# A change to a kernel

A Trainium2 kernel in Tile. Each change is traced through the code before it is run; then its result is given, and at the end why.

## The kernel

This version passes the check below.

~~~python
from contextlib import ExitStack
import concourse.bass as bass
import concourse.tile as tile
from concourse import mybir
from concourse.masks import make_identity
from concourse._compat import with_exitstack
F32 = mybir.dt.float32
AF = mybir.ActivationFunctionType
ALU = mybir.AluOpType
AX = mybir.AxisListType
PSUM = bass.MemoryType.PSUM
EPS = 1e-5
MAX_REL = 16
MASKED = -1e30
ORDER = (7, 1, 6, 0, 5, 3, 4, 2)
@with_exitstack
def tile_attn_ffn_block(
    ctx: ExitStack,
    tc: tile.TileContext,
    x: bass.AP,
    Wq: bass.AP,
    Wk: bass.AP,
    Wv: bass.AP,
    Wp: bass.AP,
    bp: bass.AP,
    rel_table: bass.AP,
    W_r: bass.AP,
    W_k: bass.AP,
    W_v: bass.AP,
    mu_r: bass.AP,
    mu_k: bass.AP,
    out: bass.AP,
):
    nc = tc.nc
    B, T, C = x.shape
    H, _, D = Wq.shape
    P = 128
    NT = T // P
    NC = C // P
    NPAIR = H // 2
    NCP = NT // 2
    CT = 2 * P
    HB = 512
    BW = P + MAX_REL
    WL = P - 1 + BW
    QD = 32
    NQ = P // QD
    QSCALE = D**-0.5
    assert (NT, NC) == (8, 2)
    const = ctx.enter_context(tc.tile_pool(name="const", bufs=1))
    ctx.enter_context(tc.manual_schedule())
    ident = const.tile([P, P], F32, name="ident")
    make_identity(nc, ident)
    wp_sb = const.tile([P, NPAIR, C], F32, name="wp_sb")
    wrT = const.tile([P, NC, C], F32, name="wrT")
    wkT = const.tile([P, NC, C], F32, name="wkT")
    wvT = const.tile([P, NC, C], F32, name="wvT")
    bp_bc = const.tile([P, C], F32, name="bp_bc")
    mu = const.tile([P, 2, NC], F32, name="mu")
    onem = const.tile([P, 2, NC], F32, name="onem")
    bm = const.tile([P, H, BW], F32, name="bm")
    mhalf = const.tile([P, 2], F32, name="mhalf")
    nc.gpsimd.memset(mhalf, -0.5)
    dram = ctx.enter_context(tc.tile_pool(name="dram", bufs=1, space=bass.MemoryType.DRAM))
    ps_l = ctx.enter_context(tc.tile_pool(name="ps_l", bufs=1, space=PSUM))
    ps_h = ctx.enter_context(tc.tile_pool(name="ps_h", bufs=1, space=PSUM))
    ps_m = ctx.enter_context(tc.tile_pool(name="ps_m", bufs=2, space=PSUM))
    small = ctx.enter_context(tc.tile_pool(name="small", bufs=4))
    ins = ctx.enter_context(tc.tile_pool(name="ins", bufs=2))
    acts = ctx.enter_context(tc.tile_pool(name="acts", bufs=2))
    def pm_tile(name):
        return ps_m.tile([P, HB], F32, tag="pm", name=name)
    def load_rows(b, c, what):
        t = ins.tile(
            [P, 2, C], F32, tag=what, name=f"{what}_{b}_{c}", bufs=2 if what == "xin" else 1
        )
        nc.sync.dma_start(
            t, x[b, c * CT : (c + 1) * CT, :].rearrange("(n p) c -> p n c", p=P)
        )
        return t
    def load_weights(pr):
        res = []
        for name, w in (("wq", Wq), ("wk", Wk)):
            t = ins.tile([P, NC, P], F32, tag=name, name=f"{name}_{pr}")
            for cc in range(NC):
                nc.sync.dma_start(
                    t[:, cc, :].rearrange("p (h d) -> p h d", d=D),
                    w[2 * pr : 2 * pr + 2, cc * P : (cc + 1) * P, :].rearrange("h p d -> p h d"),
                )
            res.append(t)
        t = ins.tile([P, 2, NC, D], F32, tag="wv", name=f"wv_{pr}")
        nc.sync.dma_start(
            t.rearrange("p h c d -> p (h c) d"),
            Wv[2 * pr : 2 * pr + 2].rearrange("h (c p) d -> p (h c) d", p=P),
        )
        res.append(t)
        return res
    def norm_stats(src, what):
        st = small.tile([P, 2, 6], F32, tag="st", name=f"st_{what}")
        mv = small.tile([P, 2, 2], F32, tag="mv", name=f"mv_{what}")
        for i in range(2):
            nc.vector.bn_stats(st[:, i, :], src[:, i, :])
            nc.vector.bn_aggr(mv[:, i, :], st[:, i, :])
        ve = small.tile([P, 2], F32, tag="ve", name=f"ve_{what}")
        nc.vector.tensor_scalar(ve, mv[:, :, 1], EPS, None, ALU.add)
        rs = small.tile([P, 2], F32, tag="rs", name=f"rs_{what}")
        nc.gpsimd.tensor_tensor(rs, ve, mhalf, ALU.pow)
        nb = small.tile([P, 2], F32, tag="nb", name=f"nb_{what}")
        nc.vector.scalar_tensor_tensor(nb, mv[:, :, 0], -1.0, rs, ALU.mult, ALU.mult)
        return rs, nb
    def normed(dst, src, rn):
        rs, nb = rn
        for i in range(2):
            nc.gpsimd.tensor_scalar(
                dst[:, i, :], src[:, i, :], rs[:, i : i + 1], nb[:, i : i + 1], ALU.mult, ALU.add
            )
    def turned(dst, src, what):
        pm = pm_tile(f"pm_t_{what}")
        pmv = pm.rearrange("p (c t) -> p c t", c=NC)
        for k in range(2):
            for cc in range(NC):
                nc.tensor.transpose(
                    pmv[:, cc, k * P : (k + 1) * P], src[:, k, cc * P : (cc + 1) * P], ident
                )
        nc.scalar.copy(dst, pmv)
    first_rows = [load_rows(0, c, "xin") for c in range(2)]
    first_w = load_weights(0)
    with tc.tile_pool(name="prep", bufs=1) as prep:
        tab = prep.tile([P, MAX_REL + 1, H], F32, name="tab")
        nc.scalar.dma_start(
            tab.rearrange("p k h -> p (k h)"),
            rel_table[0 : MAX_REL + 1, :].rearrange("k h -> (k h)").partition_broadcast(P),
        )
        raws = []
        for src in (W_r, W_k, W_v):
            raw = prep.tile([P, NC, C], F32, tag="raw", name="raw", bufs=3)
            nc.scalar.dma_start(raw, src.rearrange("(k p) c -> p k c", p=P))
            raws.append(raw)
        nc.scalar.dma_start(bp_bc, bp.partition_broadcast(P))
        for i, m in enumerate((mu_r, mu_k)):
            nc.scalar.dma_start(mu[:, i, :], m.rearrange("(k p) -> p k", p=P))
        line = prep.tile([P, H, WL], F32, name="line")
        nc.gpsimd.memset(line[:, :, 0:P], 0.0)
        nc.gpsimd.memset(line[:, :, P + MAX_REL : WL], MASKED)
        nc.vector.tensor_tensor(
            line[:, :, P : P + MAX_REL],
            tab[:, 1 : MAX_REL + 1, :].rearrange("p k h -> p h k"),
            tab[:, 0:1, :].rearrange("p k h -> p h k").to_broadcast([P, H, MAX_REL]),
            ALU.subtract,
        )
        skew = dram.tile([P, H * WL], F32, name="skew")
        nc.sync.dma_start(skew, line.rearrange("p h w -> p (h w)"))
        moved = bass.AP(
            tensor=skew.tensor,
            offset=skew.offset + P - 1,
            ap=[[H * WL - 1, P], [WL, H], [1, BW]],
        )
        nc.sync.dma_start(bm, moved)
        nc.vector.tensor_scalar(onem, mu, -1.0, 1.0, ALU.mult, ALU.add)
        for raw, dst, scale in zip(raws, (wrT, wkT, wvT), (1.0, 1.0, 0.5)):
            pm = pm_tile("pm_w")
            pmv = pm.rearrange("p (c t) -> p c t", c=NC)
            for cc in range(NC):
                for dd in range(NC):
                    nc.tensor.transpose(
                        pmv[:, cc, dd * P : (dd + 1) * P], raw[:, dd, cc * P : (cc + 1) * P], ident
                    )
            nc.scalar.mul(dst, pmv, scale)
    nc.sync.dma_start(wp_sb, Wp.rearrange("(k p) c -> p k c", p=P))
    turnp = ctx.enter_context(tc.tile_pool(name="turnp", bufs=1))
    turn_l = turnp.tile([P, NT, NQ, 2, 2, QD], F32, name="turn_l")
    nc.vector.memset(turn_l[:, NT - 1, :, 0, :, :], 0.0)
    def stages_in(b, halves):
        for c in range(NCP):
            box = {}
            def s0(c=c, box=box):
                box["x"] = first_rows[c] if b == 0 and c < 2 else load_rows(b, c, "xin")
            def s1(c=c, box=box):
                box["rn"] = norm_stats(box["x"], f"in_{b}_{c}")
            def s2(c=c, box=box):
                xn = acts.tile([P, 2, C], F32, tag="xn", name=f"xn_in_{b}_{c}")
                normed(xn, box["x"], box["rn"])
                box["xn"] = xn
            def s3(c=c, box=box):
                if c % 2 == 0:
                    halves.append(
                        acts.tile([P, NC, HB], F32, tag=f"xnT{c // 2}", name=f"xnT_{b}_{c // 2}")
                    )
                o = (c % 2) * CT
                turned(halves[c // 2][:, :, o : o + CT], box["xn"], f"in_{b}_{c}")
            yield from (s0, s1, s2, s3)
    def stages_out(b, c, oT, ys):
        box = {}
        def s0():
            box["x"] = load_rows(b, c, "xre")
            box["ao"] = acts.tile([P, 2, C], F32, tag="ao", name=f"ao_{b}_{c}")
        def mm(k):
            def go():
                pm = pm_tile(f"pm_p_{b}_{c}_{k}")
                for pr in range(NPAIR):
                    nc.tensor.matmul(
                        pm[:, :C],
                        oT[pr, c][:, k * P : (k + 1) * P],
                        wp_sb[:, pr, :],
                        start=(pr == 0),
                        stop=(pr == NPAIR - 1),
                    )
                nc.vector.tensor_tensor(box["ao"][:, k, :], pm[:, :C], bp_bc, ALU.add)
            return go
        def s3():
            box["rn"] = norm_stats(box["ao"], f"ao_{b}_{c}")
        def s4():
            y = acts.tile([P, 2, C], F32, tag=f"y{c}", name=f"y_{b}_{c}", bufs=1)
            normed(y, box["ao"], box["rn"])
            nc.gpsimd.tensor_tensor(y, y, box["x"], ALU.add)
            ys[c] = y
        return [s0, mm(0), mm(1), s3, s4]
    def stages_ffn(b, c, ys, carry):
        box = {}
        def s0():
            box["rn"] = norm_stats(ys[c], f"y_{b}_{c}")
        def s1():
            box["yn"] = acts.tile([P, 2, C], F32, tag="xn", name=f"yn_{b}_{c}")
            normed(box["yn"], ys[c], box["rn"])
        def s2():
            ynT = acts.tile([P, NC, CT + 1], F32, tag="ynT", name=f"ynT_{b}_{c}", bufs=1)
            if c == 0:
                nc.gpsimd.memset(ynT[:, :, 0], 0.0)
            else:
                nc.gpsimd.tensor_copy(ynT[:, :, 0], carry[0])
            turned(ynT[:, :, 1 : CT + 1], box["yn"], f"y_{b}_{c}")
            if c + 1 < NCP:
                carry[:] = [small.tile([P, NC], F32, tag="carry", name=f"carry_{b}_{c}")]
                nc.gpsimd.tensor_copy(carry[0], ynT[:, :, CT])
            box["ynT"] = ynT
        def mix(w, name):
            def go():
                ynT = box["ynT"]
                t = acts.tile([P, NC, CT], F32, tag=name, name=f"{name}_{b}_{c}", bufs=1)
                for cc in range(NC):
                    nc.scalar.mul(t[:, cc, :], ynT[:, cc, 0:CT], onem[:, w, cc : cc + 1])
                    nc.vector.scalar_tensor_tensor(
                        t[:, cc, :],
                        ynT[:, cc, 1 : CT + 1],
                        mu[:, w, cc : cc + 1],
                        t[:, cc, :],
                        ALU.mult,
                        ALU.add,
                    )
                box[name] = t
            return go
        def keys():
            pm = pm_tile(f"pm_k_{b}_{c}")
            pmv = pm.rearrange("p (k f) -> p k f", k=2)
            for dd in range(NC):
                for cc in range(NC):
                    nc.tensor.matmul(
                        pmv[:, dd, :],
                        wkT[:, cc, dd * P : (dd + 1) * P],
                        box["xk"][:, cc, :],
                        start=(cc == 0),
                        stop=(cc == NC - 1),
                    )
            ka = acts.tile([P, NC, CT], F32, tag="ka", name=f"ka_{b}_{c}", bufs=1)
            nc.scalar.activation(ka, pmv, AF.Relu)
            nc.gpsimd.tensor_tensor(ka, ka, ka, ALU.mult)
            box["ka"] = ka
        def second(lhs, w, what):
            pm = pm_tile(f"pm_{what}_{b}_{c}")
            pmv = pm.rearrange("p (k f) -> p k f", k=2)
            for kk in range(2):
                for cc in range(NC):
                    nc.tensor.matmul(
                        pmv[:, kk, :],
                        lhs[:, cc, kk * P : (kk + 1) * P],
                        w[:, cc, :],
                        start=(cc == 0),
                        stop=(cc == NC - 1),
                    )
            return pmv
        def gate():
            r = acts.tile([P, 2, C], F32, tag="r", name=f"r_{b}_{c}", bufs=1)
            nc.scalar.activation(r, second(box["xr"], wrT, "r"), AF.Tanh, scale=0.5)
            box["r"] = r
        def values():
            f = acts.tile([P, 2, C], F32, tag="ao", name=f"f_{b}_{c}")
            nc.vector.scalar_tensor_tensor(
                f, box["r"], 1.0, second(box["ka"], wvT, "v"), ALU.add, ALU.mult
            )
            box["f"] = f
        def s8():
            box["rn2"] = norm_stats(box["f"], f"f_{b}_{c}")
        def s9():
            f = box["f"]
            normed(f, f, box["rn2"])
            nc.gpsimd.tensor_tensor(f, f, ys[c], ALU.add)
            nc.sync.dma_start(
                out[b, c * CT : (c + 1) * CT, :].rearrange("(n p) c -> p n c", p=P), f
            )
        return [s0, s1, s2, mix(1, "xk"), mix(0, "xr"), keys, gate, values, s8, s9]
    def project(b, pr, name, w, g, half, dst, scale):
        pm = pm_tile(f"pm_{name}_{b}_{pr}_{g}")
        for cc in range(NC):
            nc.tensor.matmul(
                pm, w[:, cc, :], half[:, cc, :], start=(cc == 0), stop=(cc == NC - 1)
            )
        nc.scalar.mul(dst[:, g * HB : (g + 1) * HB], pm, scale)
    def project_v(b, pr, w, g, half, v):
        pm = pm_tile(f"pm_v_{b}_{pr}_{g}")
        pmv = pm.rearrange("p (k f) -> p k f", f=P)
        for k in range(NT // 2):
            for cc in range(NC):
                nc.tensor.matmul(
                    pmv[:, k, :],
                    half[:, cc, k * P : (k + 1) * P],
                    w[:, :, cc, :],
                    start=(cc == 0),
                    stop=(cc == NC - 1),
                )
        nc.scalar.copy(v[:, g * NT // 2 : (g + 1) * NT // 2, :], pmv)
    def scores(st, tb):
        n = (tb + 1) * P
        pool, size, tag = (ps_l, T, "sl") if n > HB else (ps_h, HB, "sh")
        s = pool.tile([P, 2, size], F32, tag=tag, name=f"s_{st['what']}_{tb}")
        for c0 in range(0, n, HB):
            c1 = min(n, c0 + HB)
            for hh in range(2):
                rows = slice(hh * D, (hh + 1) * D)
                nc.tensor.matmul(
                    s[:, hh, c0:c1],
                    st["q"][rows, tb * P : (tb + 1) * P],
                    st["k"][rows, c0:c1],
                    start=True,
                    stop=True,
                )
        return s
    def attend(st, k, o):
        pm = pm_tile(f"pm_o_{st['what']}_{k}")
        d = st["d"][k]
        long = 2 * k + 2 > NT // 2
        for jt in range(2 * k + 2):
            for hh in range(2):
                rows = slice(hh * D, (hh + 1) * D)
                if not long:
                    t0 = 0 if jt <= 2 * k else 1
                    dst = pm[rows, t0 * P : CT].rearrange("p (t j) -> p t j", j=P)
                    src = d[:, jt, t0:2, hh, :]
                elif jt <= 2 * k:
                    dst = pm[rows, :CT].rearrange("p (g j) -> p g j", j=QD)
                    src = d[:, jt, :, :, hh, :].rearrange("p q t j -> p (q t) j")
                else:
                    dst = pm[rows, :CT].rearrange("p (q t j) -> p q t j", t=2, j=QD)[:, :, 1, :]
                    src = d[:, jt, :, 1, hh, :]
                nc.tensor.matmul(
                    dst,
                    st["v"][:, jt, rows],
                    src,
                    start=(jt == 0),
                    stop=(jt == 2 * k + 1),
                )
        if long:
            nc.scalar.copy(
                o.rearrange("p (t q j) -> p t q j", t=2, j=QD),
                pm[:, :CT].rearrange("p (q t j) -> p t q j", t=2, j=QD),
            )
        else:
            nc.scalar.copy(o, pm[:, :CT])
    units = [(b, pr) for b in range(B) for pr in range(NPAIR)]
    NU = len(units)
    xnT = {b: [] for b in range(B)}
    oT = {b: {} for b in range(B)}
    ys = {b: {} for b in range(B)}
    state = {}
    weights = {0: first_w}
    def unit(u):
        if u not in state:
            b, pr = units[u]
            state[u] = {
                "what": f"{b}_{pr}",
                "q": acts.tile([P, T], F32, tag="q", name=f"q_{b}_{pr}"),
                "k": acts.tile([P, T], F32, tag="k", name=f"k_{b}_{pr}"),
                "v": acts.tile([P, NT, P], F32, tag="v", name=f"v_{b}_{pr}"),
                "d": {},
            }
        return state[u]
    def do_qk(u, name, g):
        if u < NU:
            b, pr = units[u]
            i, scale = {"q": (0, QSCALE), "k": (1, 1.0)}[name]
            project(b, pr, name, weights[u][i], g, xnT[b][g], unit(u)[name], scale)
    def do_v(u, g):
        b, pr = units[u]
        project_v(b, pr, weights[u][2], g, xnT[b][g], unit(u)["v"])
    def do_av(u, k):
        if u >= 0:
            b, pr = units[u]
            o = acts.tile([P, CT], F32, tag=f"oT{k}", name=f"oT_{b}_{pr}_{k}", bufs=NPAIR + 1)
            attend(state[u], k, o)
            oT[b][pr, k] = o
    def soft_a(u, tb, s):
        n = (tb + 1) * P
        w = min(n, BW)
        pr = units[u][1]
        nc.vector.tensor_tensor(
            s[:, :, n - w : n], s[:, :, n - w : n], bm[:, 2 * pr : 2 * pr + 2, BW - w :], ALU.add
        )
        nmax = small.tile([P, 2], F32, tag="nmax", name=f"nmax_{u}_{tb}")
        nc.vector.tensor_reduce(nmax, s[:, :, :n], AX.X, ALU.max, negate=True)
        tot = small.tile([P, 2], F32, tag="tot", name=f"tot_{u}_{tb}")
        return {"u": u, "tb": tb, "s": s, "nmax": nmax, "tot": tot, "p": []}
    def soft_exp(z, hh):
        n = (z["tb"] + 1) * P
        size, tag = (T, "pl") if n > HB else (HB, "ph")
        p = acts.tile([P, size], F32, tag=tag, name=f"p_{z['u']}_{z['tb']}_{hh}", bufs=3)
        nc.scalar.activation(
            p[:, :n],
            z["s"][:, hh, :n],
            AF.Exp,
            bias=z["nmax"][:, hh : hh + 1],
            scale=1.0,
            accum_out=z["tot"][:, hh : hh + 1],
        )
        z["p"].append(p)
    def soft_scale(z):
        n = (z["tb"] + 1) * P
        rcp = small.tile([P, 2], F32, tag="rcp", name=f"rcp_{z['u']}_{z['tb']}")
        nc.vector.reciprocal(rcp, z["tot"])
        for hh in range(2):
            p = z["p"][hh]
            nc.gpsimd.tensor_scalar(
                p[:, :n], p[:, :n], rcp[:, hh : hh + 1], 1.0, ALU.mult, ALU.mult
            )
    def turn_long(z, hh):
        tb = z["tb"]
        n = (tb + 1) * P
        nc.vector.transpose(
            turn_l[:, : tb + 1, :, tb % 2, hh, :].rearrange("p a r j -> p (a r) j"),
            z["p"][hh][:, :n].rearrange("p (a j) -> p a j", j=QD),
        )
    def shuffle(u, k):
        nj = 2 * k + 2
        d = turnp.tile([P, NT, NQ, 2, 2, QD], F32, tag="dl", name=f"d_{u}_{k}")
        for r in range(NQ):
            for q in range(NQ):
                nc.sync.dma_start(
                    d[r * QD : (r + 1) * QD, :nj, q, :, :, :].rearrange("p a t h j -> p a (t h j)"),
                    turn_l[q * QD : (q + 1) * QD, :nj, r, :, :, :].rearrange(
                        "p a t h j -> p a (t h j)"
                    ),
                )
        state[u]["d"][k] = d
    def turn_short(z):
        tb, u = z["tb"], z["u"]
        k, m = tb // 2, tb + 1
        if tb % 2:
            state[u]["d"][k] = turnp.tile(
                [P, NT // 2, 2, 2, P], F32, tag="dh", name=f"d_{u}_{k}"
            )
        d = state[u]["d"][k]
        both = 2 * m * P <= HB
        for hh in range(2):
            if hh == 0 or not both:
                pm = pm_tile(f"pm_x_{u}_{tb}_{hh}")
                pmv = pm.rearrange("p (a j) -> p a j", j=P)
            o = hh * m if both else 0
            for j in range(m):
                nc.tensor.transpose(pmv[:, o + j, :], z["p"][hh][:, j * P : (j + 1) * P], ident)
            if not both:
                nc.scalar.copy(d[:, :m, tb % 2, hh, :], pmv[:, :m, :])
        if both:
            nc.scalar.copy(
                d[:, :m, tb % 2, :, :], pmv[:, : 2 * m, :].rearrange("p (h a) j -> p a h j", h=2)
            )
    steps = [(u, tb) for u in range(NU) for tb in ORDER]
    def run_all(stages):
        for s in stages:
            s()
    run_all(stages_in(0, xnT[0]))
    for name in "kq":
        for g in range(2):
            do_qk(0, name, g)
    out_q, ffn_q, in_q, carry = [], [], [], []
    started = [False] * B
    live = {}
    live[0] = scores(unit(0), ORDER[0])
    soft = {}
    for i in range(len(steps) + 2):
        u, it = divmod(i, NT)
        b = min(u, NU - 1) // NPAIR
        pr = u % NPAIR
        if i + 1 < len(steps):
            nu, ntb = steps[i + 1]
            live[i + 1] = scores(unit(nu), ntb)
        fill = []
        if it == 0 and u < NU:
            fill = [lambda: do_v(u, 0)]
            if u + 1 < NU:
                weights[u + 1] = load_weights(units[u + 1][1])
            if pr == 0 and b + 1 < B:
                in_q = list(stages_in(b + 1, xnT[b + 1]))
        elif it == 1 and u < NU:
            fill = [lambda: do_v(u, 1)]
        elif it == 2:
            fill = [lambda: do_av(u - 1, 2)]
        elif it == 3:
            fill = [lambda: do_av(u - 1, 1)]
        elif it == 4:
            fill = [lambda: do_qk(u + 1, "k", 0), lambda: do_qk(u + 1, "q", 1)]
        elif it == 5:
            fill = [lambda: do_qk(u + 1, "k", 1)]
        elif it == 6:
            fill = [lambda: do_av(u, 3), lambda: do_qk(u + 1, "q", 0)]
        elif it == 7:
            fill = [lambda: do_av(u, 0)]
        if fill:
            fill[0]()
        if i < len(steps):
            soft[i] = soft_a(*steps[i], live.pop(i))
            soft_exp(soft[i], 0)
        for f in fill[1:]:
            f()
        if i < len(steps):
            soft_exp(soft[i], 1)
        if 0 <= i - 1 < len(steps):
            soft_scale(soft[i - 1])
        if i - 2 >= 0:
            z = soft.pop(i - 2)
            if z["tb"] >= NT // 2:
                for hh in range(2):
                    turn_long(z, hh)
                if z["tb"] % 2 == 0:
                    shuffle(z["u"], z["tb"] // 2)
            else:
                turn_short(z)
        done = None
        if it in (6, 7) and pr == NPAIR - 1 and u < NU:
            done = (b, 3 if it == 6 else 0)
        elif it in (2, 3) and pr == 0 and u > 0 and u < NU:
            done = (b - 1, 2 if it == 2 else 1)
        if ffn_q and it != 6:
            ffn_q.pop(0)()
        if out_q:
            out_q.pop(0)()
            if 0 in ys[turn_of] and not ffn_q and not started[turn_of]:
                started[turn_of] = True
                for c in range(NCP):
                    ffn_q += stages_ffn(turn_of, c, ys[turn_of], carry)
        if done:
            turn_of = done[0]
            out_q += stages_out(*done, oT[done[0]], ys[done[0]])
        if in_q and it % 2 == 1:
            in_q.pop(0)()
        if u < NU and it == 3 and pr == NPAIR - 1:
            run_all(in_q)
            in_q = []
    run_all(out_q)
    b = B - 1
    for k in (2, 1):
        do_av(NU - 1, k)
    for k in (2, 1):
        run_all(stages_out(b, k, oT[b], ys[b]))
    for c in [] if started[b] else range(NCP):
        run_all(stages_ffn(b, c, ys[b], carry))
    run_all(ffn_q)
_INS = [
    "L0_attn_x",
    "L0_attn_Wq",
    "L0_attn_Wk",
    "L0_attn_Wv",
    "L0_attn_Wp",
    "L0_attn_bp",
    "L0_attn_rel_table",
    "L0_ffn_W_r",
    "L0_ffn_W_k",
    "L0_ffn_W_v",
    "L0_ffn_mu_r",
    "L0_ffn_mu_k",
]
_OUTS = [((8, 1024, 256), "float32")]
def kernel(**inputs):
    import numpy as _np
    import concourse.bacc as _bacc
    import concourse.tile as _tile
    from concourse import mybir as _mybir
    from concourse.bass_utils import run_bass_kernel_spmd as _run
    nc = _bacc.Bacc("TRN2", target_bir_lowering=False, num_devices=1)
    arrays, args = {}, []
    for name in _INS:
        a = _np.ascontiguousarray(inputs[name])
        arrays[f"in_{name}_dram"] = a
        args.append(nc.dram_tensor(f"in_{name}_dram", a.shape, _mybir.dt.from_np(a.dtype), kind="ExternalInput").ap())
    for i, (shape, dtype) in enumerate(_OUTS):
        dt = _mybir.dt.from_np(_np.dtype(dtype))
        args.append(nc.dram_tensor(f"out_{i}_dram", shape, dt, kind="ExternalOutput").ap())
    with _tile.TileContext(nc) as tc:
        tile_attn_ffn_block(tc, *args)
    r = _run(nc, [arrays], core_ids=[0])
    got = tuple(r.results[0][f"out_{i}_dram"] for i in range(len(_OUTS)))
    return got[0]
~~~

## The check

Each version is built for the chip and then run in the instruction-level simulator with its race detector on. The run must end, and the outputs must be finite and agree with the reference within bounds. A version can fail by a data race, a semaphore race, a deadlock, NaN or inf, wrong values, a read of memory that it has not written, or a refusal by the build. The simulator fills memory that was never written with NaN and refuses most reads of bytes that still belong to an earlier tile. Tile gives a tile its slot at its first write; tiles of one tag take their slots in the order in which the code first writes them, while other ready work may be reordered; a deadlock over slots is found when the kernel is built.

## Change 1, to the kernel above

~~~diff
--- before.py
+++ after.py
@@ -78,38 +78,42 @@
             t, x[b, c * CT : (c + 1) * CT, :].rearrange("(n p) c -> p n c", p=P)
         )
         return t
-    def load_weights(pr):
+    def load_wqk(pr):
         res = []
         for name, w in (("wq", Wq), ("wk", Wk)):
-            t = ins.tile([P, NC, P], F32, tag=name, name=f"{name}_{pr}")
+            t = ins.tile([P, NC, P], F32, tag=name, name=f"{name}_{pr}", bufs=1)
             for cc in range(NC):
                 nc.sync.dma_start(
                     t[:, cc, :].rearrange("p (h d) -> p h d", d=D),
                     w[2 * pr : 2 * pr + 2, cc * P : (cc + 1) * P, :].rearrange("h p d -> p h d"),
                 )
             res.append(t)
-        t = ins.tile([P, 2, NC, D], F32, tag="wv", name=f"wv_{pr}")
+        return res
+    def load_wv(pr):
+        t = ins.tile([P, 2, NC, D], F32, tag="wv", name=f"wv_{pr}", bufs=1)
         nc.sync.dma_start(
             t.rearrange("p h c d -> p (h c) d"),
             Wv[2 * pr : 2 * pr + 2].rearrange("h (c p) d -> p (h c) d", p=P),
         )
-        res.append(t)
-        return res
+        return [t]
     def norm_stats(src, what):
         st = small.tile([P, 2, 6], F32, tag="st", name=f"st_{what}")
         mv = small.tile([P, 2, 2], F32, tag="mv", name=f"mv_{what}")
         for i in range(2):
             nc.vector.bn_stats(st[:, i, :], src[:, i, :])
+        for i in range(2):
             nc.vector.bn_aggr(mv[:, i, :], st[:, i, :])
         ve = small.tile([P, 2], F32, tag="ve", name=f"ve_{what}")
         nc.vector.tensor_scalar(ve, mv[:, :, 1], EPS, None, ALU.add)
+        nm = small.tile([P, 2], F32, tag="nm", name=f"nm_{what}")
+        nc.vector.tensor_scalar(nm, mv[:, :, 0], -1.0, None, ALU.mult)
+        return ve, nm
+    def normed(dst, src, rn, what):
+        ve, nm = rn
         rs = small.tile([P, 2], F32, tag="rs", name=f"rs_{what}")
         nc.gpsimd.tensor_tensor(rs, ve, mhalf, ALU.pow)
         nb = small.tile([P, 2], F32, tag="nb", name=f"nb_{what}")
-        nc.vector.scalar_tensor_tensor(nb, mv[:, :, 0], -1.0, rs, ALU.mult, ALU.mult)
-        return rs, nb
-    def normed(dst, src, rn):
-        rs, nb = rn
+        nc.gpsimd.tensor_tensor(nb, nm, rs, ALU.mult)
         for i in range(2):
             nc.gpsimd.tensor_scalar(
                 dst[:, i, :], src[:, i, :], rs[:, i : i + 1], nb[:, i : i + 1], ALU.mult, ALU.add
@@ -123,105 +127,60 @@
                     pmv[:, cc, k * P : (k + 1) * P], src[:, k, cc * P : (cc + 1) * P], ident
                 )
         nc.scalar.copy(dst, pmv)
-    first_rows = [load_rows(0, c, "xin") for c in range(2)]
-    first_w = load_weights(0)
-    with tc.tile_pool(name="prep", bufs=1) as prep:
-        tab = prep.tile([P, MAX_REL + 1, H], F32, name="tab")
-        nc.scalar.dma_start(
-            tab.rearrange("p k h -> p (k h)"),
-            rel_table[0 : MAX_REL + 1, :].rearrange("k h -> (k h)").partition_broadcast(P),
-        )
-        raws = []
-        for src in (W_r, W_k, W_v):
-            raw = prep.tile([P, NC, C], F32, tag="raw", name="raw", bufs=3)
-            nc.scalar.dma_start(raw, src.rearrange("(k p) c -> p k c", p=P))
-            raws.append(raw)
-        nc.scalar.dma_start(bp_bc, bp.partition_broadcast(P))
-        for i, m in enumerate((mu_r, mu_k)):
-            nc.scalar.dma_start(mu[:, i, :], m.rearrange("(k p) -> p k", p=P))
-        line = prep.tile([P, H, WL], F32, name="line")
-        nc.gpsimd.memset(line[:, :, 0:P], 0.0)
-        nc.gpsimd.memset(line[:, :, P + MAX_REL : WL], MASKED)
-        nc.vector.tensor_tensor(
-            line[:, :, P : P + MAX_REL],
-            tab[:, 1 : MAX_REL + 1, :].rearrange("p k h -> p h k"),
-            tab[:, 0:1, :].rearrange("p k h -> p h k").to_broadcast([P, H, MAX_REL]),
-            ALU.subtract,
-        )
-        skew = dram.tile([P, H * WL], F32, name="skew")
-        nc.sync.dma_start(skew, line.rearrange("p h w -> p (h w)"))
-        moved = bass.AP(
-            tensor=skew.tensor,
-            offset=skew.offset + P - 1,
-            ap=[[H * WL - 1, P], [WL, H], [1, BW]],
-        )
-        nc.sync.dma_start(bm, moved)
-        nc.vector.tensor_scalar(onem, mu, -1.0, 1.0, ALU.mult, ALU.add)
-        for raw, dst, scale in zip(raws, (wrT, wkT, wvT), (1.0, 1.0, 0.5)):
-            pm = pm_tile("pm_w")
-            pmv = pm.rearrange("p (c t) -> p c t", c=NC)
-            for cc in range(NC):
-                for dd in range(NC):
-                    nc.tensor.transpose(
-                        pmv[:, cc, dd * P : (dd + 1) * P], raw[:, dd, cc * P : (cc + 1) * P], ident
-                    )
-            nc.scalar.mul(dst, pmv, scale)
-    nc.sync.dma_start(wp_sb, Wp.rearrange("(k p) c -> p k c", p=P))
-    turnp = ctx.enter_context(tc.tile_pool(name="turnp", bufs=1))
-    turn_l = turnp.tile([P, NT, NQ, 2, 2, QD], F32, name="turn_l")
-    nc.vector.memset(turn_l[:, NT - 1, :, 0, :, :], 0.0)
-    def stages_in(b, halves):
-        for c in range(NCP):
-            box = {}
-            def s0(c=c, box=box):
-                box["x"] = first_rows[c] if b == 0 and c < 2 else load_rows(b, c, "xin")
-            def s1(c=c, box=box):
-                box["rn"] = norm_stats(box["x"], f"in_{b}_{c}")
-            def s2(c=c, box=box):
-                xn = acts.tile([P, 2, C], F32, tag="xn", name=f"xn_in_{b}_{c}")
-                normed(xn, box["x"], box["rn"])
-                box["xn"] = xn
-            def s3(c=c, box=box):
-                if c % 2 == 0:
-                    halves.append(
-                        acts.tile([P, NC, HB], F32, tag=f"xnT{c // 2}", name=f"xnT_{b}_{c // 2}")
-                    )
-                o = (c % 2) * CT
-                turned(halves[c // 2][:, :, o : o + CT], box["xn"], f"in_{b}_{c}")
-            yield from (s0, s1, s2, s3)
+    def stages_in(b, c, halves):
+        box = {}
+        def s0():
+            box["x"] = load_rows(b, c, "xin")
+        def s1():
+            box["rn"] = norm_stats(box["x"], f"in_{b}_{c}")
+        def s2():
+            box["xn"] = acts.tile([P, 2, C], F32, tag="xn", name=f"xn_in_{b}_{c}")
+            normed(box["xn"], box["x"], box["rn"], f"in_{b}_{c}")
+        def s3():
+            if c % 2 == 0:
+                halves.append(
+                    acts.tile([P, NC, HB], F32, tag=f"xnT{c // 2}", name=f"xnT_{b}_{c // 2}")
+                )
+            o = (c % 2) * CT
+            turned(halves[c // 2][:, :, o : o + CT], box["xn"], f"in_{b}_{c}")
+        return [s0, s1, s2, s3]
     def stages_out(b, c, oT, ys):
         box = {}
+        def mm(k):
+            box["pm"] = pm_tile(f"pm_p_{b}_{c}_{k}")
+            for pr in range(NPAIR):
+                nc.tensor.matmul(
+                    box["pm"][:, :C],
+                    oT[pr, c][:, k * P : (k + 1) * P],
+                    wp_sb[:, pr, :],
+                    start=(pr == 0),
+                    stop=(pr == NPAIR - 1),
+                )
+        def bias(k):
+            nc.vector.tensor_tensor(box["ao"][:, k, :], box["pm"][:, :C], bp_bc, ALU.add)
         def s0():
             box["x"] = load_rows(b, c, "xre")
             box["ao"] = acts.tile([P, 2, C], F32, tag="ao", name=f"ao_{b}_{c}")
-        def mm(k):
-            def go():
-                pm = pm_tile(f"pm_p_{b}_{c}_{k}")
-                for pr in range(NPAIR):
-                    nc.tensor.matmul(
-                        pm[:, :C],
-                        oT[pr, c][:, k * P : (k + 1) * P],
-                        wp_sb[:, pr, :],
-                        start=(pr == 0),
-                        stop=(pr == NPAIR - 1),
-                    )
-                nc.vector.tensor_tensor(box["ao"][:, k, :], pm[:, :C], bp_bc, ALU.add)
-            return go
+            mm(0)
+        def s1():
+            bias(0)
+            mm(1)
+        def s2():
+            bias(1)
+            box["rn"] = norm_stats(box["ao"], f"ao_{b}_{c}")
         def s3():
-            box["rn"] = norm_stats(box["ao"], f"ao_{b}_{c}")
-        def s4():
             y = acts.tile([P, 2, C], F32, tag=f"y{c}", name=f"y_{b}_{c}", bufs=1)
-            normed(y, box["ao"], box["rn"])
+            normed(y, box["ao"], box["rn"], f"ao_{b}_{c}")
             nc.gpsimd.tensor_tensor(y, y, box["x"], ALU.add)
             ys[c] = y
-        return [s0, mm(0), mm(1), s3, s4]
+        return [s0, s1, s2, s3]
     def stages_ffn(b, c, ys, carry):
         box = {}
         def s0():
             box["rn"] = norm_stats(ys[c], f"y_{b}_{c}")
         def s1():
             box["yn"] = acts.tile([P, 2, C], F32, tag="xn", name=f"yn_{b}_{c}")
-            normed(box["yn"], ys[c], box["rn"])
+            normed(box["yn"], ys[c], box["rn"], f"y_{b}_{c}")
         def s2():
             ynT = acts.tile([P, NC, CT + 1], F32, tag="ynT", name=f"ynT_{b}_{c}", bufs=1)
             if c == 0:
@@ -229,27 +188,29 @@
             else:
                 nc.gpsimd.tensor_copy(ynT[:, :, 0], carry[0])
             turned(ynT[:, :, 1 : CT + 1], box["yn"], f"y_{b}_{c}")
+            box["ynT"] = ynT
+        def s3():
+            ynT = box["ynT"]
             if c + 1 < NCP:
                 carry[:] = [small.tile([P, NC], F32, tag="carry", name=f"carry_{b}_{c}")]
                 nc.gpsimd.tensor_copy(carry[0], ynT[:, :, CT])
-            box["ynT"] = ynT
-        def mix(w, name):
-            def go():
-                ynT = box["ynT"]
+            for w, name in ((1, "xk"), (0, "xr")):
                 t = acts.tile([P, NC, CT], F32, tag=name, name=f"{name}_{b}_{c}", bufs=1)
                 for cc in range(NC):
                     nc.scalar.mul(t[:, cc, :], ynT[:, cc, 0:CT], onem[:, w, cc : cc + 1])
+                box[name] = t
+        def s4():
+            for w, name in ((1, "xk"), (0, "xr")):
+                for cc in range(NC):
                     nc.vector.scalar_tensor_tensor(
-                        t[:, cc, :],
-                        ynT[:, cc, 1 : CT + 1],
+                        box[name][:, cc, :],
+                        box["ynT"][:, cc, 1 : CT + 1],
                         mu[:, w, cc : cc + 1],
-                        t[:, cc, :],
+                        box[name][:, cc, :],
                         ALU.mult,
                         ALU.add,
                     )
-                box[name] = t
-            return go
-        def keys():
+        def s5():
             pm = pm_tile(f"pm_k_{b}_{c}")
             pmv = pm.rearrange("p (k f) -> p k f", k=2)
             for dd in range(NC):
@@ -261,10 +222,8 @@
                         start=(cc == 0),
                         stop=(cc == NC - 1),
                     )
-            ka = acts.tile([P, NC, CT], F32, tag="ka", name=f"ka_{b}_{c}", bufs=1)
-            nc.scalar.activation(ka, pmv, AF.Relu)
-            nc.gpsimd.tensor_tensor(ka, ka, ka, ALU.mult)
-            box["ka"] = ka
+            box["ka"] = acts.tile([P, NC, CT], F32, tag="ka", name=f"ka_{b}_{c}", bufs=1)
+            nc.scalar.activation(box["ka"], pmv, AF.Relu)
         def second(lhs, w, what):
             pm = pm_tile(f"pm_{what}_{b}_{c}")
             pmv = pm.rearrange("p (k f) -> p k f", k=2)
@@ -278,26 +237,26 @@
                         stop=(cc == NC - 1),
                     )
             return pmv
-        def gate():
-            r = acts.tile([P, 2, C], F32, tag="r", name=f"r_{b}_{c}", bufs=1)
-            nc.scalar.activation(r, second(box["xr"], wrT, "r"), AF.Tanh, scale=0.5)
-            box["r"] = r
-        def values():
+        def s6():
+            nc.gpsimd.tensor_tensor(box["ka"], box["ka"], box["ka"], ALU.mult)
+            box["r"] = acts.tile([P, 2, C], F32, tag="r", name=f"r_{b}_{c}", bufs=1)
+            nc.scalar.activation(box["r"], second(box["xr"], wrT, "r"), AF.Tanh, scale=0.5)
+        def s7():
+            box["pv"] = second(box["ka"], wvT, "v")
+        def s8():
             f = acts.tile([P, 2, C], F32, tag="ao", name=f"f_{b}_{c}")
-            nc.vector.scalar_tensor_tensor(
-                f, box["r"], 1.0, second(box["ka"], wvT, "v"), ALU.add, ALU.mult
-            )
+            nc.vector.scalar_tensor_tensor(f, box["r"], 1.0, box["pv"], ALU.add, ALU.mult)
             box["f"] = f
-        def s8():
-            box["rn2"] = norm_stats(box["f"], f"f_{b}_{c}")
+            box["rn2"] = norm_stats(f, f"f_{b}_{c}")
         def s9():
             f = box["f"]
-            normed(f, f, box["rn2"])
+            normed(f, f, box["rn2"], f"f_{b}_{c}")
             nc.gpsimd.tensor_tensor(f, f, ys[c], ALU.add)
+        def s10():
             nc.sync.dma_start(
-                out[b, c * CT : (c + 1) * CT, :].rearrange("(n p) c -> p n c", p=P), f
+                out[b, c * CT : (c + 1) * CT, :].rearrange("(n p) c -> p n c", p=P), box["f"]
             )
-        return [s0, s1, s2, mix(1, "xk"), mix(0, "xr"), keys, gate, values, s8, s9]
+        return [s0, s1, s2, s3, s4, s5, s6, s7, s8, s9, s10]
     def project(b, pr, name, w, g, half, dst, scale):
         pm = pm_tile(f"pm_{name}_{b}_{pr}_{g}")
         for cc in range(NC):
@@ -371,7 +330,7 @@
     oT = {b: {} for b in range(B)}
     ys = {b: {} for b in range(B)}
     state = {}
-    weights = {0: first_w}
+    weights = {}
     def unit(u):
         if u not in state:
             b, pr = units[u]
@@ -394,10 +353,11 @@
     def do_av(u, k):
         if u >= 0:
             b, pr = units[u]
-            o = acts.tile([P, CT], F32, tag=f"oT{k}", name=f"oT_{b}_{pr}_{k}", bufs=NPAIR + 1)
+            o = acts.tile([P, CT], F32, tag=f"oT{k}", name=f"oT_{b}_{pr}_{k}", bufs=NPAIR)
             attend(state[u], k, o)
             oT[b][pr, k] = o
-    def soft_a(u, tb, s):
+    def soft_max(i, s):
+        u, tb = steps[i]
         n = (tb + 1) * P
         w = min(n, BW)
         pr = units[u][1]
@@ -407,29 +367,27 @@
         nmax = small.tile([P, 2], F32, tag="nmax", name=f"nmax_{u}_{tb}")
         nc.vector.tensor_reduce(nmax, s[:, :, :n], AX.X, ALU.max, negate=True)
         tot = small.tile([P, 2], F32, tag="tot", name=f"tot_{u}_{tb}")
-        return {"u": u, "tb": tb, "s": s, "nmax": nmax, "tot": tot, "p": []}
-    def soft_exp(z, hh):
-        n = (z["tb"] + 1) * P
-        size, tag = (T, "pl") if n > HB else (HB, "ph")
-        p = acts.tile([P, size], F32, tag=tag, name=f"p_{z['u']}_{z['tb']}_{hh}", bufs=3)
-        nc.scalar.activation(
-            p[:, :n],
-            z["s"][:, hh, :n],
-            AF.Exp,
-            bias=z["nmax"][:, hh : hh + 1],
-            scale=1.0,
-            accum_out=z["tot"][:, hh : hh + 1],
-        )
-        z["p"].append(p)
+        return {"u": u, "tb": tb, "n": n, "s": s, "nmax": nmax, "tot": tot, "p": []}
+    def soft_exp(z):
+        size, tag, bufs = (T, "pl", 4) if z["n"] > HB else (HB, "ph", 3)
+        for hh in range(2):
+            p = acts.tile([P, size], F32, tag=tag, name=f"p_{z['u']}_{z['tb']}_{hh}", bufs=bufs)
+            nc.scalar.activation(
+                p[:, : z["n"]],
+                z["s"][:, hh, : z["n"]],
+                AF.Exp,
+                bias=z["nmax"][:, hh : hh + 1],
+                scale=1.0,
+                accum_out=z["tot"][:, hh : hh + 1],
+            )
+            z["p"].append(p)
+    def soft_rcp(z):
+        z["rcp"] = small.tile([P, 2], F32, tag="rcp", name=f"rcp_{z['u']}_{z['tb']}")
+        nc.vector.reciprocal(z["rcp"], z["tot"])
     def soft_scale(z):
-        n = (z["tb"] + 1) * P
-        rcp = small.tile([P, 2], F32, tag="rcp", name=f"rcp_{z['u']}_{z['tb']}")
-        nc.vector.reciprocal(rcp, z["tot"])
         for hh in range(2):
-            p = z["p"][hh]
-            nc.gpsimd.tensor_scalar(
-                p[:, :n], p[:, :n], rcp[:, hh : hh + 1], 1.0, ALU.mult, ALU.mult
-            )
+            p = z["p"][hh][:, : z["n"]]
+            nc.gpsimd.tensor_scalar(p, p, z["rcp"][:, hh : hh + 1], 1.0, ALU.mult, ALU.mult)
     def turn_long(z, hh):
         tb = z["tb"]
         n = (tb + 1) * P
@@ -439,7 +397,7 @@
         )
     def shuffle(u, k):
         nj = 2 * k + 2
-        d = turnp.tile([P, NT, NQ, 2, 2, QD], F32, tag="dl", name=f"d_{u}_{k}")
+        d = turnp.tile([P, nj, NQ, 2, 2, QD], F32, tag=f"d{k}", name=f"d_{u}_{k}")
         for r in range(NQ):
             for q in range(NQ):
                 nc.sync.dma_start(
@@ -458,6 +416,7 @@
             )
         d = state[u]["d"][k]
         both = 2 * m * P <= HB
+        moves = []
         for hh in range(2):
             if hh == 0 or not both:
                 pm = pm_tile(f"pm_x_{u}_{tb}_{hh}")
@@ -466,78 +425,133 @@
             for j in range(m):
                 nc.tensor.transpose(pmv[:, o + j, :], z["p"][hh][:, j * P : (j + 1) * P], ident)
             if not both:
-                nc.scalar.copy(d[:, :m, tb % 2, hh, :], pmv[:, :m, :])
+                moves.append((d[:, :m, tb % 2, hh, :], pmv[:, :m, :]))
         if both:
-            nc.scalar.copy(
-                d[:, :m, tb % 2, :, :], pmv[:, : 2 * m, :].rearrange("p (h a) j -> p a h j", h=2)
+            moves.append(
+                (d[:, :m, tb % 2, :, :], pmv[:, : 2 * m, :].rearrange("p (h a) j -> p a h j", h=2))
             )
+        return moves
     steps = [(u, tb) for u in range(NU) for tb in ORDER]
-    def run_all(stages):
-        for s in stages:
-            s()
-    run_all(stages_in(0, xnT[0]))
-    for name in "kq":
-        for g in range(2):
-            do_qk(0, name, g)
+    def run(*lists, lag=0):
+        n = max(len(s) + i * lag for i, s in enumerate(lists))
+        for t in range(n):
+            for i, s in enumerate(lists):
+                if 0 <= t - i * lag < len(s):
+                    s[t - i * lag]()
+    live = {}
+    with tc.tile_pool(name="prep", bufs=1) as prep:
+        tab = prep.tile([P, MAX_REL + 1, H], F32, name="tab")
+        nc.scalar.dma_start(
+            tab.rearrange("p k h -> p (k h)"),
+            rel_table[0 : MAX_REL + 1, :].rearrange("k h -> (k h)").partition_broadcast(P),
+        )
+        first = [stages_in(0, c, xnT[0]) for c in range(NCP)]
+        for c in range(2):
+            first[c].pop(0)()
+        weights[0] = load_wqk(0) + load_wv(0)
+        raws = []
+        for src in (W_r, W_k, W_v):
+            raw = prep.tile([P, NC, C], F32, tag="raw", name="raw", bufs=3)
+            nc.scalar.dma_start(raw, src.rearrange("(k p) c -> p k c", p=P))
+            raws.append(raw)
+        nc.scalar.dma_start(bp_bc, bp.partition_broadcast(P))
+        for i, m in enumerate((mu_r, mu_k)):
+            nc.scalar.dma_start(mu[:, i, :], m.rearrange("(k p) -> p k", p=P))
+        line = prep.tile([P, H, WL], F32, name="line")
+        nc.gpsimd.memset(line[:, :, 0:P], 0.0)
+        nc.gpsimd.memset(line[:, :, P + MAX_REL : WL], MASKED)
+        run(first[0], first[1], lag=1)
+        nc.vector.tensor_tensor(
+            line[:, :, P : P + MAX_REL],
+            tab[:, 1 : MAX_REL + 1, :].rearrange("p k h -> p h k"),
+            tab[:, 0:1, :].rearrange("p k h -> p h k").to_broadcast([P, H, MAX_REL]),
+            ALU.subtract,
+        )
+        for c in range(2, NCP):
+            first[c].pop(0)()
+        skew = dram.tile([P, H * WL], F32, name="skew")
+        nc.sync.dma_start(skew, line.rearrange("p h w -> p (h w)"))
+        moved = bass.AP(
+            tensor=skew.tensor,
+            offset=skew.offset + P - 1,
+            ap=[[H * WL - 1, P], [WL, H], [1, BW]],
+        )
+        nc.sync.dma_start(bm, moved)
+        do_qk(0, "k", 0)
+        do_qk(0, "q", 0)
+        run(first[2], first[3], lag=1)
+        do_qk(0, "k", 1)
+        do_qk(0, "q", 1)
+        weights[1] = load_wqk(1)
+        live[0] = scores(unit(0), ORDER[0])
+        nc.vector.tensor_scalar(onem, mu, -1.0, 1.0, ALU.mult, ALU.add)
+        for raw, dst, scale in zip(raws, (wrT, wkT, wvT), (1.0, 1.0, 0.5)):
+            pm = pm_tile("pm_w")
+            pmv = pm.rearrange("p (c t) -> p c t", c=NC)
+            for cc in range(NC):
+                for dd in range(NC):
+                    nc.tensor.transpose(
+                        pmv[:, cc, dd * P : (dd + 1) * P], raw[:, dd, cc * P : (cc + 1) * P], ident
+                    )
+            nc.scalar.mul(dst, pmv, scale)
+    nc.sync.dma_start(wp_sb, Wp.rearrange("(k p) c -> p k c", p=P))
+    turnp = ctx.enter_context(tc.tile_pool(name="turnp", bufs=1))
+    turn_l = turnp.tile([P, NT, NQ, 2, 2, QD], F32, name="turn_l")
+    nc.vector.memset(turn_l[:, NT - 1, :, 0, :, :], 0.0)
+    soft = {0: soft_max(0, live.pop(0))}
     out_q, ffn_q, in_q, carry = [], [], [], []
     started = [False] * B
-    live = {}
-    live[0] = scores(unit(0), ORDER[0])
-    soft = {}
+    turn_of = -1
     for i in range(len(steps) + 2):
         u, it = divmod(i, NT)
-        b = min(u, NU - 1) // NPAIR
-        pr = u % NPAIR
+        b, pr = divmod(u, NPAIR)
         if i + 1 < len(steps):
             nu, ntb = steps[i + 1]
             live[i + 1] = scores(unit(nu), ntb)
-        fill = []
+        old = soft.pop(i - 2) if i >= 2 else None
+        moves = turn_short(old) if old and i % 2 else []
+        if it == 2 and u + 1 < NU:
+            weights[u + 1] += load_wv(units[u + 1][1])
+        if it == 7 and u + 2 < NU:
+            weights[u + 2] = load_wqk(units[u + 2][1])
+        if it == 0 and pr == 0 and b + 1 < B:
+            in_q = sum((stages_in(b + 1, c, xnT[b + 1]) for c in range(NCP)), [])
+        if i < len(steps):
+            soft_exp(soft[i])
+        if i < len(steps) and i % 2:
+            soft_rcp(soft[i])
+        if i + 1 < len(steps):
+            soft[i + 1] = soft_max(i + 1, live.pop(i + 1))
+        if i < len(steps) and i % 2 == 0:
+            soft_rcp(soft[i])
+        if i < len(steps):
+            soft_scale(soft[i])
+        for dst, src in moves:
+            nc.scalar.copy(dst, src)
+        if old and i % 2 == 0:
+            for hh in range(2):
+                turn_long(old, hh)
+            if old["tb"] % 2 == 0:
+                shuffle(old["u"], old["tb"] // 2)
         if it == 0 and u < NU:
-            fill = [lambda: do_v(u, 0)]
-            if u + 1 < NU:
-                weights[u + 1] = load_weights(units[u + 1][1])
-            if pr == 0 and b + 1 < B:
-                in_q = list(stages_in(b + 1, xnT[b + 1]))
+            do_v(u, 0)
+            do_qk(u + 1, "k", 0)
         elif it == 1 and u < NU:
-            fill = [lambda: do_v(u, 1)]
+            do_v(u, 1)
         elif it == 2:
-            fill = [lambda: do_av(u - 1, 2)]
+            do_av(u - 1, 3)
         elif it == 3:
-            fill = [lambda: do_av(u - 1, 1)]
+            do_av(u - 1, 1)
         elif it == 4:
-            fill = [lambda: do_qk(u + 1, "k", 0), lambda: do_qk(u + 1, "q", 1)]
+            do_qk(u + 1, "k", 1)
         elif it == 5:
-            fill = [lambda: do_qk(u + 1, "k", 1)]
+            do_qk(u + 1, "q", 1)
         elif it == 6:
-            fill = [lambda: do_av(u, 3), lambda: do_qk(u + 1, "q", 0)]
+            do_av(u - 1, 2)
+            do_av(u, 0)
         elif it == 7:
-            fill = [lambda: do_av(u, 0)]
-        if fill:
-            fill[0]()
-        if i < len(steps):
-            soft[i] = soft_a(*steps[i], live.pop(i))
-            soft_exp(soft[i], 0)
-        for f in fill[1:]:
-            f()
-        if i < len(steps):
-            soft_exp(soft[i], 1)
-        if 0 <= i - 1 < len(steps):
-            soft_scale(soft[i - 1])
-        if i - 2 >= 0:
-            z = soft.pop(i - 2)
-            if z["tb"] >= NT // 2:
-                for hh in range(2):
-                    turn_long(z, hh)
-                if z["tb"] % 2 == 0:
-                    shuffle(z["u"], z["tb"] // 2)
-            else:
-                turn_short(z)
-        done = None
-        if it in (6, 7) and pr == NPAIR - 1 and u < NU:
-            done = (b, 3 if it == 6 else 0)
-        elif it in (2, 3) and pr == 0 and u > 0 and u < NU:
-            done = (b - 1, 2 if it == 2 else 1)
-        if ffn_q and it != 6:
+            do_qk(u + 1, "q", 0)
+        if ffn_q:
             ffn_q.pop(0)()
         if out_q:
             out_q.pop(0)()
@@ -545,23 +559,21 @@
                 started[turn_of] = True
                 for c in range(NCP):
                     ffn_q += stages_ffn(turn_of, c, ys[turn_of], carry)
+        done = None
+        if it == 6 and pr == NPAIR - 1:
+            done = (b, 0)
+        elif it in (2, 3, 6) and pr == 0 and 0 < u < NU:
+            done = (b - 1, {2: 3, 3: 1, 6: 2}[it])
         if done:
             turn_of = done[0]
             out_q += stages_out(*done, oT[done[0]], ys[done[0]])
         if in_q and it % 2 == 1:
             in_q.pop(0)()
-        if u < NU and it == 3 and pr == NPAIR - 1:
-            run_all(in_q)
-            in_q = []
-    run_all(out_q)
     b = B - 1
-    for k in (2, 1):
+    for k in (3, 1, 2):
         do_av(NU - 1, k)
-    for k in (2, 1):
-        run_all(stages_out(b, k, oT[b], ys[b]))
-    for c in [] if started[b] else range(NCP):
-        run_all(stages_ffn(b, c, ys[b], carry))
-    run_all(ffn_q)
+    run(out_q, *(stages_out(b, k, oT[b], ys[b]) for k in (3, 1, 2)), lag=3)
+    run(*(stages_ffn(b, c, ys[b], carry) for c in range(NCP)), lag=3)
 _INS = [
     "L0_attn_x",
     "L0_attn_Wq",
~~~

### Trace

1. Hunks in order.
 - `load_weights` splits into `load_wqk` and `load_wv`, tags wq, wk, wv at bufs=1.
 - `norm_stats` returns `ve, nm` (new tag nm). `normed` makes rs and nb on GpSimd.
 - `stages_in` is per chunk. `stages_out` has 4 stages with `box["pm"]` held across stages.
 - `stages_ffn` has 11 stages with `box["pv"]` held from s7 to s8.
 - oT tags go to bufs=NPAIR, pl to 4, and ph stays 3.
 - `dl` becomes tags d2 and d3. `turn_short` returns its copies as `moves`.
 - Prologue, main loop fills and tail are reordered.

2. Shapes. `"p (h d)"` with two heads in 128 columns gives D=64. H is not printed. The passing code drops an FFN batch unless its 40 stages, popped 7 per 8 iterations, fit the batch period 8·NPAIR. They need about 46 iterations, so NPAIR is at least 6 and the period L is at least 48.

3. Norm split. `nm` is written on VectorE from `mv[:, :, 0]`. `nb = nm*rs` runs on GpSimd with all operands in SBUF and on matching partitions. -mean·rstd is unchanged. Each nm is written before its `normed`, since every caller runs `norm_stats` at least one stage earlier. Closed.

4. Prologue. Loads for c=0,1 are popped, leaving three stages each. `run(first[0], first[1], lag=1)` takes t=0..3: c=0 s3 at t=2 appends halves[0], and c=1 s3 at t=3 fills its second half. Then come k0 and q0, then c=2,3 fill halves[1], then k1 and q1. Next is `weights[1] = load_wqk(1)`, after every read of unit 0's wq and wk. `bm` is loaded before `soft_max(0, ...)`, and `onem` before the first s3. Nothing is unwritten.

5. Softmax rotation. At i=0: exp(0), max(1), rcp(0), scale(0). At i=1: exp(1), rcp(1), max(2). rcp always follows its exp. pl: at even i, exp(i) writes two tiles while i-2's two await `turn_long`, four in all with bufs=4. ph: the transposes of i-2 stand before exp(i). PSUM: sl 4 banks, sh 2, pm 2, total 8. `scores(i+1)` reuses the tile of i-1, whose exp was issued earlier.

6. Is dh (bufs=1) overwritten? tb=1 is turned at it=3, tb=0 at it=5, tb=3 at it=7, tb=2 at the next it=1. `do_av(u, 0)` at it=6 precedes the tile made at it=7. At it=3, however, the `moves` copy first-writes unit u's k=0 tile before `do_av(u - 1, 1)`, the last reader of the old tile, is issued. The copy must wait for those matmuls. Could that wait close a cycle?
 - At it=3, pm_x holds one pm slot (m=2, `both` true).
 - pm_o needs the other. Its holder from it=2 is freed by an ACT copy issued in it=2, or, if it is pm_v, by s8 on VectorE.
 - s8 waits for r and an ao slot, neither of which depends on the blocked copy. An out stage at it=2 is always s3, which takes no pm tile.
 So PE reaches `do_av(u - 1, 1)`, dh is released, and the copy runs. The passing code already has this shape: ph has 3 slots, and the second exp of step i precedes `turn_short` of i-2 in code, so it waits on a later reader. No cycle.

7. wq at bufs=1. At it=7 `load_wqk(units[u + 2][1])` comes before `do_qk(u + 1, "q", 0)`, the last reader of the old wq. The DMA waits on that matmul. Does the matmul wait on anything behind the DMA on SP? It needs xnT (complete long before), the old wq, and a pm slot. The slots belong to two pm_x tiles of tb=3, freed by ACT copies into dh, itself free after it=6. None needs SP. No cycle. wk is last read at it=4. wv is last read by do_v at it=1 and reloaded at it=2. `weights[u+1]` exists before its `+=`.

8. Q/K order. For u+1: k0 at it=0, k1 at it=4, q1 at it=5, q0 at it=7. At it=7 `scores` takes tb=7, which needs q columns 896..1023 (q1) and all of k. tb=1, the first needing q0, is issued at the next it=0. in_q gives one chunk per unit, so both halves exist before the last unit of a batch at NPAIR of 6 or more.

9. d2 and d3. shuffle(u,3) is at it=4 and is read at the next it=2. shuffle(u,2) is at the next it=0 and is read at it=6. turn_l at jt=7, t=0 is still covered by the memset. For k=2, jt=5 reads only t=1.

10. FFN timing. c=0 out is queued at L-2 and popped L-1..L+2, so ys[0] exists at L+2. ys[3], ys[1], ys[2] arrive at L+6, L+10, L+14. FFN chunks start at L+3, L+14, L+25, L+36, and the last pop is L+46. The next start is at 2L+2, at least 98 for L=48, and the loop's end at 2L+1 is not reached first. No missing key and no dropped batch. oT with NPAIR slots: projection is finished well before the same k is rewritten for the next batch.

11. Tail, lag=3. out_q holds one s3; the others start at 3, 6, 9, and xre (bufs=1) is reloaded after the earlier list's s3. FFN: ynT of c+1 is written at c's time 5, after its s4. xr is rewritten at time 6 after s6 in list order. ka is rewritten at 8 after s7, r at 9 after s8. carry is written at 3 and read at 5. All close.

12. Held pm tiles. pm_p and pm_v may both be live into the next iteration. The releases are bias and s8 on VectorE; the work ahead of them needs `scores` and exp, issued before the blocked transposes. A wait, not a cycle.

13. Space. d2 12288 + d3 16384 replace 16384; pl adds 4096; oT drops 4096; weights drop 3072; nm adds 128. Growth is about 9.1 KiB. The total is about 161,900 + 6,272·NPAIR bytes: 199.5 kB at NPAIR=6 and about 212.0 kB at 8, against the about 208 KiB (about 212,800 bytes) that the Trainium skill's SBUF size section leaves usable. It fits either way, though only narrowly at 8.

14. Forecast. The riskiest accesses are the early first writes of dh at it=3 and wq at it=7. Each waits on a later PE reader that waits on nothing behind it. The remaining doubt is how the build treats those early writes, and the space if H is 16. A pass is expected.

Verdict before the run: it passes the check (chance of passing: 80 in 100).

### Result

The version passed the check.

## Why change 1 passed

A near version deadlocked:

~~~text
DeadlockException: Deadlock detected!
Tile pm_o_0_0_0_528 (needed by I-529, InstMatmult from kernel.py::313) is waiting for a slot of tag 'pm' of pool 'ps_m' (bufs=2); all of that tag's slots are held by pm_x_0_3_0_515, pm_x_0_3_1_521.
Tile d_0_1_514 (needed by I-520, InstTensorCopy from kernel.py::427) is waiting for a slot of tag 'dh' of pool 'turnp' (bufs=1); all of that tag's slots are held by d_0_0_383.
If the tiles on a line above must be live at the same time, raise bufs= for their tag or give some of them another tag.
  line 604, in kernel: with _tile.TileContext(nc) as tc:
~~~

From that version to this one (the hunks that bear on the fault; 7 others are left out):

~~~diff
--- before.py
+++ after.py
@@ -543,10 +548,8 @@
             do_qk(u + 1, "q", 1)
         elif it == 6:
+            do_av(u - 1, 2)
+            do_av(u, 0)
+        elif it == 7:
             do_qk(u + 1, "q", 0)
-            do_av(u - 1, 2)
-        if old and i % 2:
-            turn_short(old)
-        if it == 7:
-            do_av(u, 0)
         if ffn_q:
             ffn_q.pop(0)()
~~~

The easiest break is the single `dh` slot. With `ORDER`, tb=3 is turned at it=7. Its m=4 gives 2·4·128 = 1024 > `HB`, so two `pm_x` tiles take both `pm` slots until ACT copies them into `d_u_1`. That tile needs the slot of `d_u_0`, whose last reader is `do_av(u, 0)`.

The near version called `turn_short(old)` and then `if it == 7: do_av(u, 0)`. Its message shows the resulting circle: `pm_o_0_0_0_528` waits on `pm_x_0_3_0_515` and `pm_x_0_3_1_521`, while `d_0_1_514` waits on `d_0_0_383`. A slot is taken at the first write, as the stated slot rule says, and held until the tile's last use is done, which for these tiles is a read.

In this version `do_av(u, 0)` stands under `elif it == 6`, a whole iteration before those transposes. In the kernel before the change, `fill[0]()` ran `do_av(u, 0)` ahead of `turn_short` at it=7.

One early write of a `dh` tile remains. At it=3 the `moves` copy waits for `do_av(u - 1, 1)`, which comes later in the code. There m=2, 2·2·128 = 512, `both` is true, and one `pm_x` leaves the other slot for `pm_o`.

On a chip. No chip run of this version is shown, and a pass in the simulator leaves that open.

The trace in hindsight. Step 6 decided it: it placed `do_av(u, 0)` at it=6 before the tile made at it=7, and counted a single `pm_x` at it=3. Step 7 named the two tb=3 `pm_x` tiles and said `dh` is free by then, which is what the near version lacked. Step 12 is false in its reason. In odd iterations `turn_short(old)` stands before `soft_exp(soft[i])`, so the exp that `soft_rcp` needs comes after the blocked transposes in the code, and its second `ph` tile needs a slot that the transposes of i-2 free. By step 10's times `pm_p` and `pm_v` are also never live into the same iteration, so one `pm` slot is left for the hh=0 transposes. Those free a `ph` slot, the exp runs, and VectorE reaches the release. The other steps hold. Recounting gives a growth of 9,344 bytes and a base of about 161,800, in line with step 13. Step 2's NPAIR of at least 6 is an inference from FFN timing, since H is not printed; steps 8, 10 and 13 lean on it. The pass settles step 14's doubts about the early writes and the space, for the H used.

To carry over. When a transpose, copy or reader moves in a software-pipelined loop with single-slot tags, count for each iteration the PSUM slots held by tiles whose copy waits on that tag. Then check that the tag's last reader comes earlier in the code or still has a PSUM slot left.
